# A change to a kernel

A Trainium2 kernel in raw Bass. Each change is traced through the code before it is run; then its result is given, and at the end why.

## The kernel

This version passes the check below. Parts that the changes do not touch are left out, as marked.

~~~python
from contextlib import ExitStack
import concourse.bass as bass
from concourse import mybir
P = 128
ALU = mybir.AluOpType
# ... lines 6 to 18 stand in the diff
    H1, H2 = w1.shape[1], w2.shape[1]
    M1, M2 = H1 // P, H2 // P
    PAIRS = N * (N - 1) // 2
    R = 2 * P
    ROUNDS = B // R
    assert D == P and B % (2 * R) == 0 and w1.shape[0] == 2 * D + PAIRS and N == VECTORS
    PASSES = ROUNDS // 2
    Q = 4
    UNITS = 2
    QS = P // (UNITS * Q)
    COLS = 15
    JG = -(-COLS // Q)
    count = [min(JG, COLS - g * JG) for g in range(Q)]
# ... lines 32 to 38 stand in the diff
    SLOT = 64
    assert QS * SLOT == 2 * 512 and PAIR <= SLOT
    NR = N - len(SPREAD)
    groups = [list(range(a, min(a + 4, NR))) for a in range(0, NR, 4)]
    NG = len(groups)
    X = len(SPREAD)
    V = tables[SPREAD[0] - 1].shape[0]
    KP = 125
    KH = 4
# ... lines 48 to 59 stand in the diff
        def ps(name, shape):
            return ctx.enter_context(nc.psum_tensor(name, shape, F32))
# ... lines 62 to 102 stand in the diff
        def split_count(n):
            return PIECES.index(n) + 1
        def piece(n, hi):
            if n < X:
                return (t_hi if hi else t_lo)[0:KP, T0[n]:T0[n + 1]].rearrange("p t d -> p (t d)")
            a, b = W_PIECES[n - X]
# ... lines 109 to 135 stand in the diff
        pads_zero = sem("pads_zero")
        dense_w_in = sem("dense_w_in")
        mlp_w_in = sem("mlp_w_in")
        dense_w_sum = sem("dense_w_sum")
        x_hi_made = sem("x_hi_made")
        x_lo_made = sem("x_lo_made")
        idx_in = [sem(f"idx_in{v}") for v in range(4)]
        dense_in = [sem(f"dense_in{u}") for u in range(2)]
        gathered = [[sem(f"gathered{u}_{k}") for k in range(NG)] for u in range(2)]
        tiles_begun = sem("tiles_begun")
        weights_left = sem("weights_left")
        pauses_begun = sem("pauses_begun")
        pauses_made = sem("pauses_made")
# ... lines 149 to 155 stand in the diff
        dots_done = sem("dots_done")
        inter_by_act = sem("inter_by_act")
        inter_by_dve = sem("inter_by_dve")
        quadrants_begun = sem("quadrants_begun")
        h1_done = sem("h1_done")
        relu1_done = sem("relu1_done")
        h2_done = sem("h2_done")
# ... lines 163 to 169 stand in the diff
            return isinstance(i, int)
        def items_made(i, r, k=0):
# ... lines 172 to 181 stand in the diff
                step((i, 1), (i, 0))
                step((i + 1, 0), (i, 1))
            last_step(PASSES - 1)
        block = ctx.enter_context(nc.Block())
        @block.sync
        def _(sp):
            def load_idx(i, v):
                sp.dma_start(idx[v][:], ids[bass.ds(i * (4 * P) + v * P, P), :]).then_inc(idx_in[v], 16)
            def load_dense(i, v):
                u = v % 2
                sp.dma_start(rows[u][:, 0, :], dense[bass.ds(i * (4 * P) + v * P, P), :]).then_inc(dense_in[u], 16)
            def load_table(n):
# ... lines 194 to 201 stand in the diff
                    load_dense(0, n)
                    load_idx(0, n + 1)
            load_idx(0, 3)
# ... lines 205 to 232 stand in the diff
            def pause(i, v, n):
                if static(i) and i == 0 and v == 0 and n == 0:
                    pool.wait_ge(ident_made, 1)
                else:
                    pool.wait_ge(pauses_made, i * (4 * PAUSES) + v * PAUSES + n)
                pool.sem_inc(pauses_begun, 1)
                pool.memset(unread, 0.0).then_inc(pauses_made, 1)
            def gather_tile(i, v, first):
                pool.wait_ge(idx_in[v], i * 16 + 16)
                pool.wait_ge(transposed, i * (4 * NG) + groups_of(v - 1))
                pool.sem_inc(tiles_begun, 1)
                for k, group in enumerate(groups):
                    for s in group:
                        if s == NR - 8 and first and v == 1:
                            pool.wait_ge(lo_made, split_count(DENSE_W))
                            pool.sem_inc(weights_left, 1)
                        if ORDER[s]:
# ... lines 250 to 262 stand in the diff
            pool.memset(ident[:], 1.0).then_inc(ident_set, 1)
            pool.wait_ge(ident_set, 1)
            pool.affine_select(out=ident[:], in_=ident[:], compare_op=ALU.is_equal, fill=0.0, base=0,
                               pattern=[[-1, P]], channel_multiplier=1).then_inc(ident_made, 1)
            for v in range(4):
                gather_tile(0, v, True)
            with pool.Fori(0, PASSES - 1) as i:
# ... lines 270 to 272 left out
        def _(pe):
            def transpose_rows(i, v, ks):
                u = v % 2
                for k in ks:
                    group = groups[k]
                    kk = v * NG + k
                    n_gathers = len([s for s in group if ORDER[s]])
                    pe.wait_ge(gathered[u][k], i * (32 * n_gathers) + (v // 2 + 1) * 16 * n_gathers)
                    if k == 0:
                        pe.wait_ge(dense_in[u], i * 32 + (v // 2 + 1) * 16)
                    freed = vecs_by_dve if kk % 2 else vecs_by_act
                    pe.wait_ge(freed, i * (2 * NG) + kk // 2 + 1)
# ... lines 285 to 291 stand in the diff
                    end = (v + 1) * NG
                    pe.wait_ge(vecs_by_act, i * (2 * NG) + (end + 1) // 2 + 1)
                    pe.wait_ge(vecs_by_dve, i * (2 * NG) + end // 2 + 1)
                    if v % 2 == 0:
                        pe.wait_ge(fetched, items_made(i, v // 2))
# ... lines 297 to 345 stand in the diff
                        pe.wait_ge(relu1_done, i * (2 * M1) + r * M1 + m - 1)
                    for at in range(3 * (JG + 1)):
                        if at < 2 * (JG + 1):
                            jj, w, x = at // 2, (w_hi, w_lo)[at % 2], x_hi
# ... lines 350 to 356 stand in the diff
            def layer2(i, r, m):
                if m == 0:
                    pe.wait_ge(mlp_w_in, 64)
                    pe.wait_ge(relu1_done, i * (2 * M1) + (r + 1) * M1)
                for k in range(M1):
                    last = pe.matmul(mlp_ps[m], w2_sb[:, k, m * P:(m + 1) * P], h1_sb[:, k, :],
                                     start=(k == 0), stop=(k == M1 - 1))
                last.then_inc(h2_done, 1)
            def layer3(i, r):
                pe.wait_ge(relu2_done, i * (2 * M2) + (r + 1) * M2)
                for k in range(M2):
                    last = pe.matmul(mlp_ps[0][0:1], w3_sb[:, k:k + 1], h2_sb[:, k, :],
# ... lines 369 to 423 stand in the diff
                transpose_rows(i, 2, range(NG))
                layer1(i, 0, 0)
                dots(i, 2, 0)
                layer1(i, 0, 1, 2)
                dots(i, 2, 1)
                transpose_rows(i, 3, (0, 1))
                layer1(i, 0, 3)
                transpose_rows(i, 3, (2,))
                layer2(i, 0, 0)
                layer2(i, 0, 1)
                transpose_rows(i, 3, (3, 4))
                dots(i, 3, 0)
                layer3(i, 0)
                dots(i, 3, 1)
                layer1(i, 1, *range(M1))
                layer2(i, 1, 0)
                layer2(i, 1, 1)
                layer3(i, 1)
            passes(pe, step, last_step)
        def copy_vecs(eng, copy, i, v, k, done):
            kk = v * NG + k
            a, n = groups[k][0], len(groups[k])
            eng.wait_ge(transposed, i * (4 * NG) + groups_of(0) + kk + 1)
            copy(vecs[v // 2][:, v % 2, :, a:a + n],
                 vec_ps[kk % 2][:, 0:n * P].rearrange("p (f b) -> p b f", f=n)).then_inc(done, 1)
        def products_of(q, a, n):
            o = q % 2 * N
            return dots_ps[q * 32:q * 32 + N, :, o + a:o + a + n].rearrange("p s j -> p j s")
        def inter_of(u, q, g, a, n):
            return inter[g * 32:g * 32 + N, a:a + n, u * (Q * QS) + q * QS:u * (Q * QS) + (q + 1) * QS]
        def in_turn(x):
# ... lines 455 to 467 stand in the diff
                if n == DENSE_W:
                    act.wait_ge(dense_w_sum, 1)
                nc.scalar.copy(piece(n, True), staged_piece(n)).then_inc(hi_made, 1)
            def take_vectors(i, v, *ks):
                for k in ks:
# ... lines 473 to 492 stand in the diff
                        act.wait_ge(mlp_w_in, 64)
                    act.wait_ge(h1_done, i * (2 * M1) + r * M1 + m + 1)
                    nc.scalar.activation(h1_sb[:, m, :], mlp_ps[m % 2], ACT.Relu,
                                         bias=b1_sb[:, m:m + 1]).then_inc(relu1_done, 1)
            def rectify2(i, r, *ms):
                for m in ms:
                    act.wait_ge(h2_done, i * (2 * M2) + r * M2 + M2)
                    nc.scalar.activation(h2_sb[:, m, :], mlp_ps[m], ACT.Relu,
                                         bias=b2_sb[:, m:m + 1]).then_inc(relu2_done, 1)
            def step(now, prev):
                i, r = now
# ... lines 504 to 552 stand in the diff
                take_products(i, 2, 0)
                rectify1(i, 0, 1, 2)
                take_products(i, 2, 1)
                take_vectors(i, 3, 1)
                rectify1(i, 0, 3)
                split_input(i, 2)
                rectify2(i, 0, 0, 1)
                take_vectors(i, 3, 3)
                take_products(i, 3, 0)
                take_products(i, 3, 1)
                split_input(i, 3)
                rectify1(i, 1, *range(M1))
                rectify2(i, 1, 0, 1)
# ... lines 566 to 598 stand in the diff
                dve.tensor_tensor(piece(n, False), staged_piece(n), piece(n, True).bitcast(F32),
                                  ALU.subtract).then_inc(lo_made, 1)
            def make_mask():
                dve.wait_ge(mask_begun, 1)
                dve.tensor_copy(mask_f, mask_i).then_inc(mask_steps, 1)
                dve.wait_ge(mask_steps, 1)
                for g in range(Q):
                    mine = slice(g * 32, (g + 1) * 32)
                    dve.tensor_scalar(mask_f[mine], mask_f[mine], -float(g * (32 + JG) + SECOND // 2), None,
                                      ALU.add).then_inc(mask_steps, 1)
                dve.wait_ge(mask_steps, Q + 1)
                dve.tensor_tensor(mask_f, mask_f, mask_f, ALU.mult).then_inc(mask_steps, 1)
                dve.wait_ge(mask_steps, Q + 2)
                dve.tensor_scalar(mask[:], mask_f, 40.0, None, ALU.is_gt).then_inc(mask_steps, 1)
                dve.wait_ge(mask_steps, Q + 3)
                dve.memset(inter[:], 0.0).then_inc(pads_zero, 1)
                dve.memset(vecs[0][:, :, :, N:], 0.0).then_inc(pads_zero, 1)
            def sum_dense_weights():
                dve.wait_ge(dense_w_in, 16)
                dve.wait_ge(staged[DENSE_W], 16)
                dense_part = staged_piece(DENSE_W)
                dve.tensor_tensor(dense_part, dense_part, w_dense2, ALU.add).then_inc(dense_w_sum, 1)
            def take_vectors(i, v, *ks):
                for k in ks:
                    assert (v * NG + k) % 2 == 1
# ... lines 624 to 630 stand in the diff
                        dve.copy_predicated(
                            inter_of(u, q, g, a, n),
# ... lines 633 to 691 stand in the diff
                take_vectors(i, 2, 1, 3)
                merge_products(i, 2, 0)
                merge_products(i, 2, 1)
                take_vectors(i, 3, 0, 2)
                split_input(i, 2)
                take_vectors(i, 3, 4)
                merge_products(i, 3, 0)
                keep_y(i, 0)
                merge_products(i, 3, 1)
                split_input(i, 3)
                keep_y(i, 1)
            passes(dve, step, last_step)
TABLES = [f"tbl_{f}" for f in range(26)]
INPUTS = ["r_dense_features", "ids", *TABLES, "W_top1", "b_top1", "W_top2", "b_top2", "W_top3"]
def columns_of_pairs():
    pairs = {}
    for c in range(15):
        for i in range(VECTORS):
            if 0 < (i - c) % VECTORS <= 13:
                pairs[i, c] = c
            elif 1 <= c <= 12 and i != c + 14:
                pairs[i, c] = c + 14
    assert len({frozenset(p) for p in ((i, j) for (i, _), j in pairs.items())}) == len(pairs) == 351
    return pairs
def lay_out_w1(w1):
    import numpy as np
    n, d = VECTORS, 128
    laid = np.zeros((128, 5, w1.shape[1]), w1.dtype)
    for (i, c), j in columns_of_pairs().items():
        g, jj = divmod(c, 4)
        a, b = sorted((ORDER[i], ORDER[j]))
        laid[32 * g + i, jj] = w1[d + a * n - a * (a + 1) // 2 + b - a - 1]
    laid[:, 4] = w1[:d]
    return laid.reshape(128, -1)
def kernel(**inputs):
    import numpy as np
    import concourse.bacc as bacc
    from concourse.bass_utils import run_bass_kernel_spmd
# ... lines 730 to 743 stand in the diff
~~~

## The check

Each version is built for the chip and then run in the instruction-level simulator with its race detector on. The run must end, and the outputs must be finite and agree with the reference within bounds. A version can fail by a data race, a semaphore race, a deadlock, NaN or inf, wrong values, a read of memory that it has not written, or a refusal by the build. The simulator fills memory that was never written with NaN and refuses most reads of bytes that still belong to an earlier tile.

## Change 1, to the kernel above

~~~diff
--- before.py
+++ after.py
@@ -6,13 +6,12 @@
 ACT = mybir.ActivationFunctionType
 F32 = mybir.dt.float32
 I32 = mybir.dt.int32
-F16 = mybir.dt.float16
 U32 = mybir.dt.uint32
 F32R = mybir.dt.float32r
 VECTORS = 27
-SPREAD = (1, 5, 6, 9, 14, 18, 24, 26, 2)
+SPREAD = (1, 5, 6, 9, 14, 18, 24, 26, 2, 8)
 ORDER = [f for f in range(VECTORS) if f not in SPREAD] + list(SPREAD)
-def dlrm_tower(nc, dense, ids, ids_spread_rows, tables, w1, w1_laid, b1, w2, b2, w3, out):
+def dlrm_tower(nc, dense, ids, ids_by_item, tables, w1, w1_laid, b1, w2, b2, w3, out):
     B, D = dense.shape
     F = len(tables)
     N = F + 1
@@ -32,7 +31,7 @@
     SECOND = 14
     merged = [(max(1, g * JG), min(12, g * JG + JG - 1) - max(1, g * JG) + 1) for g in range(Q)]
     PER_UNIT = Q * Q
-    NA, ND = UNITS * PER_UNIT + 1, UNITS * PER_UNIT
+    NA = ND = UNITS * PER_UNIT
     U = UNITS * 2
     NP = 32
     PAIR = 2 * N
@@ -48,12 +47,13 @@
     KT = [tables[f - 1].shape[0] // KP for f in SPREAD]
     T0 = [sum(KT[:n]) for n in range(X + 1)]
     LONG, SHORT = max(KT), min(KT)
-    assert all(tables[f - 1].shape[0] == KP * KT[n] and KT[n] in (LONG, SHORT) for n, f in enumerate(SPREAD))
-    assert KP * LONG <= 2048
-    halves = [-(-kt // KH) for kt in KT]
-    H0 = [sum(halves[:n]) for n in range(X + 1)]
+    assert all(tables[f - 1].shape[0] == KP * KT[n] for n, f in enumerate(SPREAD))
+    PARTS = [{8: ((0, 4), (4, 4)), 10: ((0, 3), (3, 3), (6, 2), (8, 2))}[kt] for kt in KT]
+    H0 = [sum(len(p) for p in PARTS[:n]) for n in range(X + 1)]
     H = H0[X]
-    assert X == 9 and NG == 5 and halves == [2] * 8 + [3]
+    RING = 3
+    NB = 2
+    assert X == 10 and NG == 5 and H % RING == 0 and X % NB == 0
     with ExitStack() as ctx:
         def sb(name, shape, dt=F32):
             return ctx.enter_context(nc.sbuf_tensor(name, shape, dt))
@@ -62,41 +62,37 @@
         def sem(name):
             return ctx.enter_context(nc.semaphore(name))
         ident = sb("ident", [P, P])
-        idx = [sb(f"idx{v}", [P, F], I32) for v in range(4)]
+        idx_sb = sb("idx_sb", [P, 4, NR - 1], I32)
+        idx = [idx_sb[:, v] for v in range(4)]
         rows = [sb(f"rows{u}", [P, NR, D]) for u in range(2)]
         vecs = [sb(f"vecs{s}", [P, 2, P, NP]) for s in range(2)]
-        inter = sb("inter", [P, JG + 1, P])
+        inter = sb("inter", [P, JG, P])
         x_hi = sb("x_hi", [P, JG + 1, R], F32R)
         x_lo = sb("x_lo", [P, JG + 1, R], F32R)
         w_hi = sb("w_hi", [P, JG + 1, H1], F32R)
         w_lo = sb("w_lo", [P, JG + 1, H1], F32R)
         w2_sb = sb("w2_sb", [P, M1, H2])
-        w3_sb = sb("w3_sb", [P, M2])
-        b1_sb = sb("b1_sb", [P, M1])
-        b2_sb = sb("b2_sb", [P, M2])
+        small = sb("small", [P, M1 + 2 * M2])
+        b1_sb, b2_sb, w3_sb = small[:, 0:M1], small[:, M1:M1 + M2], small[:, M1 + M2:]
         h1_sb = sb("h1_sb", [P, M1, R])
         h2_sb = h1_sb[:, 0:M2, :]
         w_dense1 = rows[1][:, NR - 8:NR - 4, :].rearrange("p s d -> p (s d)")
         w_dense2 = rows[1][:, NR - 4:NR, :].rearrange("p s d -> p (s d)")
         assert H1 == 4 * D
-        ids_wide = sb("ids_wide", [P, 2 * B], F16)
-        ids_i = ids_wide[32:32 + X].bitcast(I32)
-        y_sb = ids_wide[32:33].bitcast(F32)
-        ids_t = ids_wide[0:X, 0:B + R]
-        pick = ids_wide[0:X, B + R:B + R + X * P].rearrange("p (k q) -> p k q", q=P)
-        unread = ids_wide[64:P, 0:8 * P].bitcast(F32)
-        pick_f = vecs[0][:].rearrange("p t b n -> p (t b n)")[0:X, 0:X * P].rearrange("p (k q) -> p k q", q=P)
+        ids_sb = sb("ids_sb", [P, NB, R], I32)
+        y_wide = sb("y_wide", [P, 2 * R])
+        y_sb = y_wide[0:1].rearrange("p (r n) -> p r n", r=2)
+        unread = y_wide[64:P]
         row_of_i = [inter[:, n, 0:kt].bitcast(I32) for n, kt in enumerate((LONG, SHORT))]
         mask_i = inter[:, 2, 0:JG].bitcast(I32)
         mask_f = inter[:, 3, 0:JG]
-        row_of = {kt: sb(f"row_of{kt}", [P, kt]) for kt in (LONG, SHORT)}
         t_hi = sb("t_hi", [P, T0[X], D], F32R)
         t_lo = sb("t_lo", [P, T0[X], D], F32R)
         mask = sb("mask", [P, JG], I32)
-        onehot = [[sb(f"onehot{b}_{h}", [P, KH, R], F32R) for h in range(2)] for b in range(2)]
+        onehot = [sb(f"onehot{n}", [P, KH, R], F32R) for n in range(RING)]
         W_PIECES = ((0, 2), (4, 5), (2, 4))
         FIRST_W, DENSE_W, LAST_W = range(X, X + 3)
-        PIECES = [0, 1, 2, 3, 4, 5, DENSE_W, 6, 7, 8, FIRST_W, LAST_W]
+        PIECES = [0, 1, 2, 3, 4, 5, DENSE_W, *range(6, X), FIRST_W, LAST_W]
         N_PIECES = X + len(W_PIECES)
         SIZE = SHORT * D
         assert 8 * SIZE <= 2 * P * NP and SIZE == 2 * H1 == M1 * R and sorted(PIECES) == list(range(N_PIECES))
@@ -109,27 +105,24 @@
             return (w_hi if hi else w_lo)[:, a:b, :].rearrange("p j n -> p (j n)")
         def staged_piece(n):
             if n < X:
-                at = n % 8 * SIZE
+                at = (n if n < 8 else (n - 8) * 2) * SIZE
                 return vecs[1][:].rearrange("p t b n -> p (t b n)")[0:KP, at:at + KT[n] * D]
             if n == DENSE_W:
                 return w_dense1
             return h1_sb[:].rearrange("p m r -> p (m r)")
         vec_ps = [ps(f"vec_ps{k}", [P, 512]) for k in range(2)]
         dots_ps = ps("dots_ps", [P, QS, SLOT])
-        ids_ps = ps("ids_ps", [P, 512])[:, 0:R]
+        row_ps = ps("row_ps", [P, 512])
+        row_of = {LONG: row_ps[:, 0:LONG], SHORT: row_ps[:, LONG:LONG + SHORT]}
         fetch_ps = ps("fetch_ps", [P, 512])[:, 0:R]
         mlp_ps = [ps(f"mlp_ps{m}", [P, 512])[:, 0:R] for m in range(2)]
         ident_set = sem("ident_set")
         ident_made = sem("ident_made")
-        picks_zero = sem("picks_zero")
-        picks_made = sem("picks_made")
-        picks_cast = sem("picks_cast")
         rows_counted = sem("rows_counted")
         rows_cast = sem("rows_cast")
+        ids_in = [sem(f"ids_in{n}") for n in range(NB)]
         mask_begun = sem("mask_begun")
         mask_steps = sem("mask_steps")
-        ids_in = sem("ids_in")
-        ids_cast = sem("ids_cast")
         staged = [sem(f"staged{n}") for n in range(N_PIECES)]
         hi_made = sem("hi_made")
         lo_made = sem("lo_made")
@@ -149,7 +142,6 @@
         transposed = sem("transposed")
         vecs_by_act = sem("vecs_by_act")
         vecs_by_dve = sem("vecs_by_dve")
-        ids_spread = sem("ids_spread")
         compared = sem("compared")
         onehot_used = sem("onehot_used")
         fetched = sem("fetched")
@@ -163,7 +155,8 @@
         relu2_done = sem("relu2_done")
         y_done = sem("y_done")
         y_kept = sem("y_kept")
-        out_written = sem("out_written")
+        y_free = sem("y_free")
+        out_written = [sem(f"out_written{r}") for r in range(2)]
         def groups_of(tiles):
             return (tiles + 2) * NG
         def static(i):
@@ -172,10 +165,10 @@
             return i * (2 * X) + (r + 1) * X + k
         def halves_made(i, r, k=0):
             return i * (2 * H) + (r + 1) * H + H0[k]
-        def buffer(k, h):
-            return onehot[(k + h // 2) % 2][h % 2]
-        def blocks_of(k, h):
-            return range(h * KH, min(h * KH + KH, KT[k]))
+        def part_buffer(k, h):
+            return onehot[(H0[k] + h) % RING]
+        def ids_count(i, r, k):
+            return i * (2 * (X // NB) * 16) + ((r + 1) * (X // NB) + k // NB + 1) * 16
         def passes(eng, step, last_step):
             step((0, 0), None)
             with eng.Fori(0, PASSES - 1) as i:
@@ -194,8 +187,17 @@
                 src = tables[SPREAD[n] - 1].rearrange("(p t) d -> p (t d)", t=KT[n])
                 for a, b in ((0, 112), (112, KP)):
                     sp.dma_start(staged_piece(n)[a:b], src[a:b]).then_inc(staged[n], 16)
+            def load_ids(i, r, k):
+                r, k = r + k // X, k % X
+                if not (static(i) and i == 0 and r == -1 and k < NB):
+                    done = halves_made(i, r) + H0[k - NB + 1] if k >= NB else halves_made(i, r) - H + H0[X + k - NB + 1]
+                    sp.wait_ge(compared, done)
+                sp.dma_start(ids_sb[0:KP, k % NB, :],
+                             ids_by_item[k:k + 1, bass.ds((i * 2 + r + 1) * R, R)].to_broadcast([KP, R])).then_inc(
+                    ids_in[k % NB], 16)
             load_idx(0, 0)
-            sp.dma_start(ids_i[:], ids_spread_rows).then_inc(ids_in, 16)
+            for k in range(NB):
+                load_ids(0, -1, k)
             for n in range(8):
                 load_table(n)
                 if n < 2:
@@ -205,28 +207,45 @@
             sp.dma_start(staged_piece(DENSE_W), w1_laid[:, 4 * H1:5 * H1]).then_inc(staged[DENSE_W], 16)
             sp.dma_start(w_dense2, w1[D + PAIRS:2 * D + PAIRS, :]).then_inc(dense_w_in, 16)
             sp.dma_start(staged_piece(FIRST_W), w1_laid[:, 0:2 * H1]).then_inc(staged[FIRST_W], 16)
-            sp.wait_ge(lo_made, split_count(1))
-            load_table(8)
+            for k in range(NB, X + NB):
+                load_ids(0, -1, k)
+                for n in range(8, X):
+                    if k == n - 3:
+                        sp.wait_ge(lo_made, split_count((n - 8) * 2 + 1))
+                        load_table(n)
             with nc.allow_non_contiguous_dma(reason="a few hundred numbers, once"):
-                sp.dma_start(b1_sb[:], b1.rearrange("(m p) -> p m", p=P)).then_inc(mlp_w_in, 16)
-                sp.dma_start(b2_sb[:], b2.rearrange("(m p) -> p m", p=P)).then_inc(mlp_w_in, 16)
-                sp.dma_start(w3_sb[:], w3.rearrange("(m p) o -> p (m o)", p=P)).then_inc(mlp_w_in, 16)
+                sp.dma_start(b1_sb, b1.rearrange("(m p) -> p m", p=P)).then_inc(mlp_w_in, 16)
+                sp.dma_start(b2_sb, b2.rearrange("(m p) -> p m", p=P)).then_inc(mlp_w_in, 16)
+                sp.dma_start(w3_sb, w3.rearrange("(m p) o -> p (m o)", p=P)).then_inc(mlp_w_in, 16)
             sp.dma_start(w2_sb[:], w2.rearrange("(m p) n -> p m n", p=P)).then_inc(mlp_w_in, 16)
             sp.wait_ge(lo_made, split_count(FIRST_W))
             sp.dma_start(staged_piece(LAST_W), w1_laid[:, 2 * H1:4 * H1]).then_inc(staged[LAST_W], 16)
-            def refill(i, v, more):
+            def refill(i, v):
                 sp.wait_ge(transposed, i * (4 * NG) + groups_of(v + 1))
                 load_dense(*((i, v + 2) if v < 2 else (i + 1, v - 2)))
-                if more:
-                    load_idx(i + 1, v)
-            with sp.Fori(0, PASSES - 1) as i:
-                for v in range(4):
-                    refill(i, v, True)
-            for v in range(2):
-                refill(PASSES - 1, v, False)
-            sp.wait_ge(y_kept, ROUNDS)
-            sp.dma_start(out.rearrange("t o -> o t"), y_sb[:]).then_inc(out_written, 16)
-            sp.wait_ge(out_written, 16)
+                load_idx(i + 1, v)
+            def write_y(i, r):
+                sp.wait_ge(y_kept, i * 2 + r + 1)
+                sp.dma_start(out[bass.ds((i * 2 + r) * R, R), :].rearrange("t o -> o t"), y_sb[:, r, :]).then_inc(
+                    out_written[r], 16)
+            def step(now, prev):
+                i, r = now
+                for k in range(NB, X + NB):
+                    load_ids(i, r, k)
+                    if k == 4:
+                        refill(i, r * 2)
+                    if k == 6:
+                        refill(i, r * 2 + 1)
+                if prev:
+                    write_y(*prev)
+            def last_step(i):
+                write_y(i, 0)
+                write_y(i, 1)
+            for r in range(2):
+                sp.sem_inc(out_written[r], 16)
+            passes(sp, step, last_step)
+            for r in range(2):
+                sp.wait_ge(out_written[r], 16 + 16 * PASSES)
         @block.gpsimd
         def _(pool):
             PAUSES = NR - 1
@@ -250,13 +269,9 @@
                             f = ORDER[s]
                             nc.gpsimd.indirect_dma_start(
                                 out=rows[v % 2][:, s, :], out_offset=None, in_=tables[f - 1][:, :],
-                                in_offset=bass.IndirectOffsetOnAxis(ap=idx[v][:, f - 1:f].bitcast(U32), axis=0),
+                                in_offset=bass.IndirectOffsetOnAxis(ap=idx[v][:, s - 1:s].bitcast(U32), axis=0),
                             ).then_inc(gathered[v % 2][k], 16)
                             pause(i, v, s - 1)
-            pool.memset(pick_f[:], 0.0).then_inc(picks_zero, 1)
-            pool.wait_ge(picks_zero, 1)
-            pool.affine_select(out=pick_f[:], in_=pick_f[:], compare_op=ALU.not_equal, fill=1.0, base=0,
-                               pattern=[[-1, X], [0, P]], channel_multiplier=1).then_inc(picks_made, 1)
             for n, kt in enumerate((LONG, SHORT)):
                 pool.iota(row_of_i[n], pattern=[[1, kt]], base=0, channel_multiplier=kt).then_inc(rows_counted, 1)
             pool.iota(mask_i, pattern=[[-1, JG]], base=0, channel_multiplier=1).then_inc(mask_begun, 1)
@@ -285,7 +300,7 @@
                     for n, s in enumerate(group):
                         last = pe.transpose(vec_ps[kk % 2][:, n * P:(n + 1) * P], rows[u][:, s, :], ident[:])
                     last.then_inc(transposed, 1)
-            def dots(i, v, u, spread=None):
+            def dots(i, v, u):
                 vs = vecs[v // 2][:, v % 2]
                 first = static(i) and i == 0 and v == 0
                 if u == 0:
@@ -297,49 +312,33 @@
                     if first:
                         pe.wait_ge(pads_zero, 2)
                 if not (first and u == 0):
-                    pe.wait_ge(inter_by_act, i * (4 * NA) + v * NA + u * (1 + PER_UNIT))
+                    pe.wait_ge(inter_by_act, i * (4 * NA) + v * NA + u * PER_UNIT)
                     pe.wait_ge(inter_by_dve, i * (4 * ND) + v * ND + u * PER_UNIT)
                 for h in range(2):
-                    if h and spread:
-                        pe.wait_ge(compared, spread[2])
                     for n in range(QS):
                         b = u * UNITS * 2 * QS + h * 2 * QS + n * 2
                         last = pe.matmul(dots_ps[h * 64:h * 64 + 64, n, 0:PAIR],
                                          vs[:, b:b + 2, :].rearrange("p b f -> p (b f)"), vs[:, b:b + 2, 0:N],
                                          start=True, stop=True)
-                        if h and spread and n == 0:
-                            spread_ids(*spread[:2])
                     last.then_inc(dots_done, 1)
-            def spread_ids(round_, k):
-                pe.matmul(ids_ps, pick[:, k, :], ids_t[:, bass.ds(round_ * R, R)],
-                          start=True, stop=True).then_inc(ids_spread, 1)
-            def fetch(k, items, halves_before, spread=None):
-                for h in range(halves[k]):
-                    pe.wait_ge(compared, halves_before + h + 1)
-                    if h == 0:
-                        if not (static(items) and items == 0):
-                            pe.wait_ge(fetched, items)
-                    if h == halves[k] - 1 and spread:
-                        pe.wait_ge(compared, spread[2])
-                    for n, t in enumerate(blocks_of(k, h)):
+            def fetch(i, r, k):
+                items, before = items_made(i, r, k), halves_made(i, r, k)
+                for h, (a, n) in enumerate(PARTS[k]):
+                    pe.wait_ge(compared, before + h + 1)
+                    if h == 0 and not (static(items) and items == 0):
+                        pe.wait_ge(fetched, items)
+                    for t in range(a, a + n):
                         for part in (t_hi, t_lo):
-                            last = pe.matmul(fetch_ps, part[0:KP, T0[k] + t, :], buffer(k, h)[0:KP, n, :],
+                            last = pe.matmul(fetch_ps, part[0:KP, T0[k] + t, :], part_buffer(k, h)[0:KP, t - a, :],
                                              start=(t == 0 and part is t_hi),
                                              stop=(t == KT[k] - 1 and part is t_lo))
-                            if spread and h == halves[k] - 1 and n == 0 and part is t_hi:
-                                spread_ids(*spread[:2])
                     last.then_inc(onehot_used, 1)
-            def spread_of(i, r, k):
-                return i * 2 + r + 1 + k // X, k % X, halves_made(i, r + k // X, k % X)
-            def fetch_item(i, r, k):
-                spread = {0: 1, 1: 3, 3: 4, 4: 6, 6: 8, 8: 9}
-                fetch(k, items_made(i, r, k), halves_made(i, r, k), spread_of(i, r, spread[k]) if k in spread else None)
             def layer1(i, r, *ms):
-                tiles = i * 4 + (r + 1) * 2
+                parts = i * 8 + (r + 1) * 4
                 for m in ms:
                     if m == 0:
                         pe.wait_ge(lo_made, N_PIECES)
-                        pe.wait_ge(x_hi_made, tiles)
+                        pe.wait_ge(x_hi_made, parts)
                         if not (static(i) and i == 0 and r == 0):
                             pe.wait_ge(y_kept, i * 2 + r)
                     elif m >= 2:
@@ -350,7 +349,7 @@
                         else:
                             jj, w, x = at - 2 * (JG + 1), w_hi, x_lo
                             if m == 0 and jj == 0:
-                                pe.wait_ge(x_lo_made, tiles)
+                                pe.wait_ge(x_lo_made, parts)
                         last = pe.matmul(mlp_ps[m % 2], w[:, jj, m * P:(m + 1) * P], x[:, jj, :],
                                          start=(at == 0), stop=(at == 3 * (JG + 1) - 1))
                     last.then_inc(h1_done, 1)
@@ -369,55 +368,50 @@
                                      start=(k == 0), stop=(k == M2 - 1))
                 last.then_inc(y_done, 1)
             pe.sem_inc(transposed, groups_of(0))
-            pe.wait_ge(picks_cast, 1)
-            pe.wait_ge(ids_cast, 1)
-            spread_ids(0, 0)
             def step(now, prev):
                 i, r = now
                 v = r * 2
                 if prev:
                     transpose_rows(i, v, (0, 1))
-                    fetch_item(i, r, 0)
+                    fetch(i, r, 0)
                     transpose_rows(i, v, (2, 3, 4))
                     layer1(*prev, 0)
                 else:
                     for k in range(X):
-                        pe.wait_ge(compared, H0[k + 1])
-                        if k == X - 1:
-                            pe.wait_ge(ids_cast, 2)
-                        spread_ids((k + 1) // X, (k + 1) % X)
                         pe.wait_ge(lo_made, split_count(k))
-                        fetch(k, k, H0[k])
+                        fetch(0, -1, k)
                         if k == 4:
                             pe.wait_ge(ident_made, 1)
-                        if k >= 4:
+                        if 4 <= k < 9:
                             transpose_rows(i, v, (k - 4,))
-                    fetch_item(i, r, 0)
-                dots(i, v, 0, spread_of(i, r, 2))
-                fetch_item(i, r, 1)
+                    fetch(i, r, 0)
+                dots(i, v, 0)
+                fetch(i, r, 1)
                 if prev:
                     layer1(*prev, 1)
                     layer1(*prev, 2)
                 else:
                     transpose_rows(i, v + 1, (0, 1))
-                fetch_item(i, r, 2)
+                fetch(i, r, 2)
                 dots(i, v, 1)
                 if prev:
                     transpose_rows(i, v + 1, (0, 1))
+                fetch(i, r, 3)
+                if prev:
                     layer1(*prev, 3)
                 transpose_rows(i, v + 1, (2, 3, 4))
-                fetch_item(i, r, 3)
-                dots(i, v + 1, 0, spread_of(i, r, 5))
-                fetch_item(i, r, 4)
+                fetch(i, r, 4)
+                dots(i, v + 1, 0)
+                fetch(i, r, 5)
                 if prev:
                     layer2(*prev, 0)
-                fetch_item(i, r, 5)
-                dots(i, v + 1, 1, spread_of(i, r, 7))
-                fetch_item(i, r, 6)
+                fetch(i, r, 6)
+                dots(i, v + 1, 1)
+                fetch(i, r, 7)
                 if prev:
                     layer2(*prev, 1)
-                fetch_item(i, r, 7)
-                fetch_item(i, r, 8)
+                fetch(i, r, 8)
+                fetch(i, r, 9)
                 if prev:
                     layer3(*prev)
             def last_step(i):
@@ -455,13 +449,11 @@
             return x.rearrange("p (h s two) -> p h two s", two=2, s=QS)
         @block.scalar
         def _(act):
-            def copy_fetched(slot, k, halves_used):
-                act.wait_ge(onehot_used, halves_used)
-                nc.scalar.copy(vecs[slot][:, :, :, NR + k],
-                               fetch_ps.rearrange("p (t b) -> p t b", t=2)).then_inc(fetched, 1)
-            def copy_items(i, r, *ks):
+            def copy_fetched(i, r, *ks):
                 for k in ks:
-                    copy_fetched((r + 1) % 2, k, halves_made(i, r, k) + halves[k])
+                    act.wait_ge(onehot_used, halves_made(i, r, k) + len(PARTS[k]))
+                    nc.scalar.copy(vecs[(r + 1) % 2][:, :, :, NR + k],
+                                   fetch_ps.rearrange("p (t b) -> p t b", t=2)).then_inc(fetched, 1)
             act.sem_inc(vecs_by_act, 1)
             def split(n):
                 act.wait_ge(staged[n], 32 if n < X else 16)
@@ -473,20 +465,20 @@
                     assert (v * NG + k) % 2 == 0
                     copy_vecs(act, nc.scalar.copy, i, v, k, vecs_by_act)
             def take_products(i, v, u):
-                if u == 0:
-                    if not (static(i) and i == 0 and v == 0):
-                        act.wait_ge(x_lo_made, i * 4 + v)
-                    nc.scalar.copy(inter[:, JG, :].rearrange("p (h two s) -> p h two s", two=2, s=QS),
-                                   in_turn(vecs[v // 2][:, v % 2, :, 0])).then_inc(inter_by_act, 1)
+                if u == 0 and not (static(i) and i == 0 and v == 0):
+                    act.wait_ge(x_lo_made, i * 8 + v * 2)
                 for q in range(Q):
                     act.wait_ge(dots_done, i * (8 * UNITS) + v * 2 * UNITS + u * 2 + q // 2 + 1)
                     for g in range(Q):
                         nc.scalar.copy(inter_of(u, q, g, 0, count[g]),
                                        products_of(q, g * JG, count[g])).then_inc(inter_by_act, 1)
             def split_input(i, v):
+                mine = slice((v % 2) * P, (v % 2 + 1) * P)
+                nc.scalar.copy(x_hi[:, JG, mine].rearrange("p (h two s) -> p h two s", two=2, s=QS),
+                               in_turn(vecs[v // 2][:, v % 2, :, 0])).then_inc(x_hi_made, 1)
                 act.wait_ge(inter_by_act, i * (4 * NA) + (v + 1) * NA)
                 act.wait_ge(inter_by_dve, i * (4 * ND) + (v + 1) * ND)
-                nc.scalar.copy(x_hi[:, :, (v % 2) * P:(v % 2 + 1) * P], inter[:]).then_inc(x_hi_made, 1)
+                nc.scalar.copy(x_hi[:, 0:JG, mine], inter[:]).then_inc(x_hi_made, 1)
             def rectify1(i, r, *ms):
                 for m in ms:
                     if m == 0:
@@ -504,49 +496,49 @@
                 v = r * 2
                 if prev:
                     take_vectors(i, v, 0)
-                    copy_items(i, r, 0)
+                    copy_fetched(i, r, 0)
                     take_vectors(i, v, 2, 4)
                     rectify1(*prev, 0)
                 else:
                     for n in range(2):
                         split(n)
                     for n in range(X):
-                        copy_fetched(0, n, H0[n + 1])
+                        copy_fetched(0, -1, n)
                         if n + 2 < X:
                             if n + 2 == 6:
                                 split(DENSE_W)
                             split(n + 2)
-                        if n in (4, 6):
+                        if n in (4, 6, 8):
                             take_vectors(i, v, n - 4)
-                    take_vectors(i, v, 4)
                     split(FIRST_W)
-                    copy_items(i, r, 0)
+                    copy_fetched(i, r, 0)
                     act.wait_ge(pads_zero, 1)
                 take_products(i, v, 0)
-                copy_items(i, r, 1)
+                copy_fetched(i, r, 1)
                 if prev:
                     rectify1(*prev, 1, 2)
                 else:
                     take_vectors(i, v + 1, 1)
-                copy_items(i, r, 2)
+                copy_fetched(i, r, 2)
                 take_products(i, v, 1)
                 if prev:
                     take_vectors(i, v + 1, 1)
-                    rectify1(*prev, 3)
                 else:
                     split(LAST_W)
+                copy_fetched(i, r, 3)
+                if prev:
+                    rectify1(*prev, 3)
                 split_input(i, v)
                 take_vectors(i, v + 1, 3)
-                copy_items(i, r, 3)
+                copy_fetched(i, r, 4)
                 take_products(i, v + 1, 0)
-                copy_items(i, r, 4)
-                copy_items(i, r, 5)
+                copy_fetched(i, r, 5, 6)
                 take_products(i, v + 1, 1)
-                copy_items(i, r, 6)
+                copy_fetched(i, r, 7)
                 if prev:
                     rectify2(*prev, 0, 1)
                 split_input(i, v + 1)
-                copy_items(i, r, 7, 8)
+                copy_fetched(i, r, 8, 9)
             def last_step(i):
                 take_vectors(i, 2, 0, 2, 4)
                 rectify1(i, 0, 0)
@@ -566,33 +558,23 @@
             passes(act, step, last_step)
         @block.vector
         def _(dve):
-            def compare(k, items, halves_before):
-                kt = KT[k]
-                for h in range(halves[k]):
+            def compare(i, r, k, first=0, last=None):
+                r, k = r + k // X, k % X
+                before = halves_made(i, r, k)
+                for h, (a, n) in list(enumerate(PARTS[k]))[first:last]:
                     if h == 0:
-                        dve.wait_ge(ids_spread, items + 1)
-                    if h == 2:
-                        dve.wait_ge(onehot_used, halves_before - 1)
-                    elif not (static(items) and items < 2):
-                        dve.wait_ge(onehot_used, halves_before + h - (2 if k == 0 or (k, h) == (1, 0) else 3))
-                    n = len(blocks_of(k, h))
+                        dve.wait_ge(ids_in[k % NB], ids_count(i, r, k))
+                    if not (static(before) and before + h < RING):
+                        dve.wait_ge(onehot_used, before + h - RING + 1)
                     dve.tensor_tensor(
-                        buffer(k, h)[0:KP, 0:n],
-                        ids_ps[0:KP].rearrange("p (o r) -> p o r", o=1).to_broadcast([KP, n, R]),
-                        row_of[kt][0:KP, h * KH:h * KH + n].rearrange("p (t o) -> p t o", o=1).to_broadcast([KP, n, R]),
+                        part_buffer(k, h)[0:KP, 0:n],
+                        ids_sb[0:KP, k % NB, :].rearrange("p (o r) -> p o r", o=1).to_broadcast([KP, n, R]),
+                        row_of[KT[k]][0:KP, a:a + n].rearrange("p (t o) -> p t o", o=1).to_broadcast([KP, n, R]),
                         ALU.is_equal).then_inc(compared, 1)
-            def compare_items(i, r, *ks):
-                for k in ks:
-                    compare(k % X, items_made(i, r, k), halves_made(i, r + k // X, k % X))
             dve.sem_inc(vecs_by_dve, 1)
             dve.wait_ge(rows_counted, 2)
             for n, kt in enumerate((LONG, SHORT)):
-                dve.tensor_copy(row_of[kt][:], row_of_i[n]).then_inc(rows_cast, 1)
-            dve.wait_ge(picks_made, 1)
-            dve.tensor_copy(pick, pick_f).then_inc(picks_cast, 1)
-            dve.memset(ids_t[:, B:], 0.0)
-            dve.wait_ge(ids_in, 16)
-            dve.tensor_copy(ids_t[:, 0:R], ids_i[:, 0:R]).then_inc(ids_cast, 1)
+                dve.tensor_copy(row_of[kt], row_of_i[n]).then_inc(rows_cast, 1)
             dve.wait_ge(rows_cast, 2)
             def split(n):
                 dve.wait_ge(hi_made, split_count(n))
@@ -624,7 +606,7 @@
                     copy_vecs(dve, dve.tensor_copy, i, v, k, vecs_by_dve)
             def merge_products(i, v, u):
                 for q in range(Q):
-                    dve.wait_ge(inter_by_act, i * (4 * NA) + v * NA + 1 + u * PER_UNIT + (q + 1) * Q)
+                    dve.wait_ge(inter_by_act, i * (4 * NA) + v * NA + u * PER_UNIT + (q + 1) * Q)
                     dve.sem_inc(quadrants_begun, 1)
                     for g, (c, n) in enumerate(merged):
                         a = c - g * JG
@@ -633,59 +615,73 @@
                             mask[g * 32:g * 32 + N, a:a + n].rearrange("p (j s) -> p j s", s=1).to_broadcast([N, n, QS]),
                             products_of(q, c + SECOND, n)).then_inc(inter_by_dve, 1)
             def split_input(i, v):
-                dve.wait_ge(x_hi_made, i * 4 + v + 1)
                 mine = slice((v % 2) * P, (v % 2 + 1) * P)
-                dve.tensor_tensor(x_lo[:, :, mine], inter[:], x_hi[:, :, mine].bitcast(F32),
+                dve.wait_ge(x_hi_made, i * 8 + v * 2 + 1)
+                turned = [x[:, JG, mine].rearrange("p (h two s) -> p h two s", two=2, s=QS) for x in (x_hi, x_lo)]
+                dve.tensor_tensor(turned[1], in_turn(vecs[v // 2][:, v % 2, :, 0]), turned[0].bitcast(F32),
+                                  ALU.subtract).then_inc(x_lo_made, 1)
+                dve.wait_ge(x_hi_made, i * 8 + v * 2 + 2)
+                dve.tensor_tensor(x_lo[:, 0:JG, mine], inter[:], x_hi[:, 0:JG, mine].bitcast(F32),
                                   ALU.subtract).then_inc(x_lo_made, 1)
             def keep_y(i, r):
                 dve.wait_ge(y_done, i * 2 + r + 1)
-                dve.tensor_copy(in_turn(y_sb[:, bass.ds((i * 2 + r) * R, R)]),
+                dve.wait_ge(out_written[r], i * 16 + 16)
+                dve.sem_inc(y_free, 1)
+                dve.tensor_copy(in_turn(y_sb[:, r, :]),
                                 mlp_ps[0][0:1].rearrange("p (h two s) -> p h two s", two=2, s=QS)).then_inc(y_kept, 1)
             def step(now, prev):
                 i, r = now
                 v = r * 2
                 if prev:
                     take_vectors(i, v, 1, 3)
-                    compare_items(i, r, 1, 2)
+                    compare(i, r, 1)
+                    compare(i, r, 2, 0, 1)
                 else:
-                    compare(0, 0, 0)
+                    compare(0, -1, 0)
                     make_mask()
-                    dve.tensor_copy(ids_t[:, R:B], ids_i[:, R:B]).then_inc(ids_cast, 1)
                     for k in range(X):
                         if k == 5:
                             sum_dense_weights()
                         if k == 6:
                             split(DENSE_W)
                         split(k)
+                        compare(0, -1, k, 2)
                         if k + 1 < X:
-                            compare(k + 1, k + 1, H0[k + 1])
-                        if k == 6:
-                            take_vectors(i, v, 1)
+                            compare(0, -1, k + 1, 0, 2)
+                        if k in (6, 8):
+                            take_vectors(i, v, k - 5)
                     dve.wait_ge(lo_made, split_count(X - 1))
                     dve.memset(vecs[1][:, :, :, N:], 0.0)
-                    compare_items(i, r, 0)
-                    take_vectors(i, v, 3)
-                    compare_items(i, r, 1, 2)
+                    compare(i, r, 0)
+                    compare(i, r, 1)
                     split(FIRST_W)
+                    compare(i, r, 2, 0, 1)
                 merge_products(i, v, 0)
                 if not prev:
                     take_vectors(i, v + 1, 0)
-                compare_items(i, r, 3)
+                compare(i, r, 2, 1)
+                compare(i, r, 3)
+                compare(i, r, 4, 0, 1)
                 merge_products(i, v, 1)
                 if prev:
                     take_vectors(i, v + 1, 0)
                 else:
                     split(LAST_W)
+                compare(i, r, 4, 1)
                 take_vectors(i, v + 1, 2)
                 split_input(i, v)
                 take_vectors(i, v + 1, 4)
-                compare_items(i, r, 4, 5)
+                compare(i, r, 5)
+                compare(i, r, 6, 0, 1)
                 merge_products(i, v + 1, 0)
-                compare_items(i, r, 6, 7)
+                compare(i, r, 6, 1)
+                compare(i, r, 7)
+                compare(i, r, 8, 0, 1)
                 merge_products(i, v + 1, 1)
-                compare_items(i, r, 8)
+                compare(i, r, 8, 1)
+                compare(i, r, 9)
+                compare(i, r, 10)
                 split_input(i, v + 1)
-                compare_items(i, r, 9)
                 if prev:
                     keep_y(*prev)
             def last_step(i):
@@ -730,14 +726,17 @@
     nc = bacc.Bacc("TRN2", target_bir_lowering=False, num_devices=1, dynamic_dma_scratch_size=2048)
     given = {name: np.ascontiguousarray(inputs[name]) for name in INPUTS}
     given["W_top1_laid"] = lay_out_w1(given["W_top1"])
-    given["ids_spread"] = np.ascontiguousarray(given["ids"][:, [f - 1 for f in SPREAD]].T)
+    ids = given["ids"]
+    given["ids"] = np.concatenate([ids, ids[:256]])[:, [f - 1 for f in ORDER[1:VECTORS - len(SPREAD)]]]
+    given["ids_by_item"] = np.concatenate([ids, ids[:256]])[:, [f - 1 for f in SPREAD]].T
+    given = {name: np.ascontiguousarray(a) for name, a in given.items()}
     arrays, aps = {}, {}
     for name, a in given.items():
         arrays[f"in_{name}"] = a
         aps[name] = nc.dram_tensor(f"in_{name}", a.shape, mybir.dt.from_np(a.dtype), kind="ExternalInput").ap()
     batch = aps["r_dense_features"].shape[0]
     out = nc.dram_tensor("out", (batch, 1), F32, kind="ExternalOutput").ap()
-    dlrm_tower(nc, aps["r_dense_features"], aps["ids"], aps["ids_spread"], [aps[t] for t in TABLES], aps["W_top1"],
+    dlrm_tower(nc, aps["r_dense_features"], aps["ids"], aps["ids_by_item"], [aps[t] for t in TABLES], aps["W_top1"],
                aps["W_top1_laid"], aps["b_top1"], aps["W_top2"], aps["b_top2"], aps["W_top3"], out)
     r = run_bass_kernel_spmd(nc, [arrays], core_ids=[0])
     return r.results[0]["out"]
~~~

### Trace

1. Hunks in order.
- `SPREAD` gains table 8: X=10, NR=17; `NA = ND = 32`.
- `PARTS`, `H0`, `RING = 3`, `NB = 2`.
- SBUF: `idx_sb`, `inter` without row JG, `small`, `ids_sb`, `y_wide`, three `onehot`, longer `t_hi`/`t_lo`.
- `staged_piece` offsets; `row_of` moves to PSUM `row_ps`; semaphores `ids_in[2]`, `out_written[2]`, `y_free`.
- `part_buffer`, `ids_count`.
- SP: `load_ids`, `refill`, `write_y`.
- Pool: index column `s - 1`, picks removed.
- PE: spread matmuls removed, new `fetch`, `parts` counts, new order.
- ACT: two-part `split_input`, new order.
- DVE: new `compare`, `split_input`, `keep_y`.
- Host: padded, reordered ids.

2. Constants. Groups are 4,4,4,4,1, so NG=5. Table 8's size is not printed; `H % RING == 0` needs KT=10. Then H0 = 0,2,…,16,20,24 and T0[X]=84. With KT=8, H=22 would fail the assert.

3. Space, bytes per partition: vecs 65536, rows 17408, x 10240, w 20480, w2 4096, h1 4096, tables 86016, onehot 12288, inter, ids_sb and y_wide 2048 each, ident 512, idx 256, small 32, mask 16. Sum 227120. The Trainium skill, "SBUF — State Buffer", gives 224 KiB; less the 2048 scratch that is 227328, leaving at most 208 bytes for padding. PSUM: 2+2+1+1+2 = 8 banks.

4. Operands. `row_of` gets an fp32 write from DVE after `rows_counted` 2, and `dve.wait_ge(rows_cast, 2)` precedes the first compare. The compare has one PSUM input and one int32 SBUF input, converted to fp32, exact for these ids. Only DVE touches `row_ps`, so no second engine enters that bank. `memset(inter[:])` follows the read of `row_of_i`. `unread` takes partitions 64 to 127, `y_sb` partition 0.

5. Ids ring. Can load k overwrite slot k%2 while item k-2 is read? It waits `compared >= halves_made + H0[k-1]`. Prologue: k=2 waits 2, k=10 waits 24-24+H0[9]=20, k=11 waits 24, the ends of items 0, 8 and 9. `ids_count(0,-1,0)`=16; `compare(i,1,10)` waits 160i+256, which is 2i+3 rounds of 80 plus 16. One load per semaphore is outstanding, because the next waits for compares that follow this wait. The last columns start at 2·PASSES·R = B, inside the 256 padded entries. `load_idx(PASSES, 0)` and `(PASSES, 1)` read rows B to B+255, also padded.

6. Onehot ring. Part j writes buffer j%3 after `onehot_used >= j-2`, so part j-3 is consumed: j=3 waits 1, j=24 waits 22. PE waits `compared >= j+1`. Parts of 3,3,2,2 cover t=0 to 9, with `start` at t=0 and `stop` at t=9.

7. Staging. Table 8 covers elements 0 to 1279 (slots 0,1), loaded after `lo_made` 2. Table 9 covers 2048 to 3327 (slots 2,3), after `lo_made` 4. ACT's first write to `vecs[1]`, `copy_fetched(0,0,0)`, follows `compare(0,0,0)`, which follows `dve.wait_ge(lo_made, split_count(X - 1))`.

8. Does the prologue cycle? `compare(k+1,0,2)` waits `onehot_used` 2k+1 (for k=8 it is 19), needing `split(k)`, just issued, and `fetched` k. ACT's `split(8)` at n=6 needs SP past load 5 (`compared` 8); `split(9)` needs load 6 (`compared` 10). Both are reached earlier. The group 3 transpose needs DVE's take at k=6, group 4 needs ACT's at n=6. SP waits `lo_made` 12 before loading item 2, and DVE issues `split(FIRST_W)` ahead of `compare(i, r, 2, 0, 1)`. Every wait points backwards.

9. Steady step, counts relative to the round.
- Parts 5 to 8 wait 3 to 6, from fetches 1 and 2, ahead of `dots(i, v, 1)`.
- Part 9 waits 7; fetch 3 precedes the transposes that DVE's next take needs.
- Parts 10 to 12 wait 8 to 10; fetch 4 needs `fetched` +4, copied before ACT's `split_input`.
- Parts 17 to 19 wait 15 to 17; fetch 8 needs ACT's copy of item 7.
- Parts 22 and 23 wait 20 and 21; fetch 9 needs copy 8, behind ACT's `split_input(i, v + 1)`, whose `inter_by_dve` count is complete after `merge_products(i, v + 1, 1)`.
- SP's refill at k=6 waits for tile v+1's transposes, which need only items up to 3 and takes issued before `compare(i, r, 5)`.
No cycle appears.

10. The new unguarded copy into `x_hi[:, JG, mine]`. Its neighbours on ACT: `rectify1(*prev, 3)` has waited for all four `h1_done`, so layer 1 has finished with `x_hi` and `x_lo`; `last_step` has the same order. Its source, column 0 of `vecs`, is covered by `take_products` waiting `dots_done`, after PE's waits on `vecs_by_act` and `vecs_by_dve`. Counts are two per tile: `layer1(0,0)` waits 4, `take_products` of tile 1 waits `x_lo_made` 2, the `inter` subtraction of tile 0.

11. DVE now reads column 0 of `vecs` too. Is the rewrite four tiles later ordered? ACT waits `x_lo_made` at the next tile; for odd tiles the chain runs on through `inter_by_act`, PE and `transposed` to DVE's write. The next step's `copy_fetched` writes column 17 of the same tensor unordered with this read, but different bytes. PE's `inter_by_act` waits are 0+16, 32, 48; the merge waits 4, 8, 12, 16: consistent with NA=32.

12. Output. `keep_y(0,r)` waits 16, met only by `sp.sem_inc(out_written[r], 16)`, since `write_y(0,r)` waits `y_kept`, raised after that wait. `keep_y(1,r)` waits 32, the end of that DMA. Each r is written PASSES times, matching `16 + 16 * PASSES`. The Trainium skill, "DMA: Bandwidth & Descriptors", says a DMA semaphore must be 0 at first DMA use; here it holds 16. The increment is ordered before both the DMA and the wait, so counts stay exact, yet a refusal is possible.

13. Tail. The last item-1 load and `load_idx(PASSES, 0/1)` are never waited on. Nothing reads or rewrites their targets afterwards. Whether the block's end drains them, the Trainium skill does not say.

14. Index column `s - 1` matches `ORDER[1:17]`, 16 columns on both sides; `lay_out_w1` reads the same `ORDER`. The removed pick, `ids_cast` and `ids_spread` waits guarded only removed buffers and the removed uses of `pick_f`, a view of `vecs[0]`.

15. Weighing. No fault is certain on the printed lines. Possible ones, by order met: the small SBUF margin or table 8's size at build, then the preset `out_written`, then the unwaited tail DMAs. The riskiest new access is ACT's write of `x_hi[:, JG, mine]`, closed by `act.wait_ge(h1_done, ...)` in `rectify1(*prev, 3)`. The forecast is a pass.

Verdict before the run: it passes the check (chance of passing: 64 in 100).

### Result

The version failed with a semaphore race.

~~~text
SemaphoreRace: The program ends on core 0 but no engine of the core is ordered after these semaphore increments. Wait for each on core 0 before the program ends (a plain Pool drain also waits for Pool's own DMAs):
  semaphore $105 ids_in1: SP (I-403) (incremented it to 656)
  semaphore $130 idx_in1: SP (I-361) (incremented it to 80)
~~~

## Trying a fix

Step 13 found this. `ids_in1` at 656 is item 1's last load, `ids_count(PASSES - 1, 0, X + 1)`, while compares stop at 640. `idx_in1` at 80 is `load_idx(PASSES, 1)`, so PASSES is 4. SP needs final waits, also on the sibling semaphores.

~~~diff
--- before.py
+++ after.py
@@ -247,4 +247,6 @@
             for r in range(2):
                 sp.wait_ge(out_written[r], 16 + 16 * PASSES)
+                sp.wait_ge(idx_in[r], 16 + 16 * PASSES)
+                sp.wait_ge(ids_in[r], ids_count(PASSES - 1, 0, X + r))
         @block.gpsimd
         def _(pool):
~~~

Each `ids_in` gets 6 prologue loads and 5 in each of 7 steps, 41 · 16 = 656; `idx_in[0]` and `idx_in[1]` get 5 loads, 80. The waits equal these totals, so SP ends after the named increments and cannot hang, all loads having been issued earlier. Both numbers agree with the message. The remaining risk is a wrong value that the race report hid, which seems small. Chance of passing: 90 in 100.

The patched version passed the check.

The run confirms that waiting for each semaphore's final count ends the race and that the outputs agree; the patched version was not run on a chip. The patch cures the fault and keeps the whole change, its surplus prefetches included. The waits on `idx_in[0]` and `ids_in[0]` go beyond the message, and no run tested them alone. The try's "SP needs final waits, also on the sibling semaphores" is too strong: for `ids_in[0]`, DVE's `compare(i, r, 10)` in the last step already waits for 656, and the message does not name `idx_in[0]`. Leaving out the last loads, as `if more:` did for the index loads, could be another mend; no run tried it.

## Why change 1 failed

The rule comes from the message: before the program ends, some engine must be ordered after each DMA's semaphore increment.

Before the change, `if more:` and `refill(PASSES - 1, v, False)` kept index loads from running past the last pass, and SP ended by waiting on its last DMA. The new closing `out_written` waits do not cover the prefetches: the Trainium skill, "DMA: Bandwidth & Descriptors", states that completion is not first-in-first-out per issuing engine.

The trace in hindsight. Step 13 found the lines: "The last item-1 load and `load_idx(PASSES, 0/1)` are never waited on." It then left open "Whether the block's end drains them". It tested only the data side (no later reader or writer) and in effect assumed that an unwaited increment is tolerated.

Step 15 then said "No fault is certain on the printed lines" and listed this last, by order met, among the possible ones. That is the deciding false step: the missing waits are missing on every schedule.

The printed code showed the hazard. The diff removes the `if more:` guard, whose effect was to avoid an unconsumed final load, and no step listed that removal. Comparing the final count with the highest wait gives a gap of one load, 16, on `ids_in[1]` and on `idx_in[1]`. The same gap stands on `idx_in[0]`, which the message does not name, so a gap is a place to look and not yet a fault. The highest wait on `idx_in` rests on the body of Pool's loop, which is left out above; the message bears it out for `idx_in[1]`.

The other suspects, the SBUF margin and the preset `out_written`, stand unchanged in the patched version, which passes.

To carry over. When a change removes the last-trip guard from a prefetch, or prefetches past the last consumer into padded input, compare each DMA semaphore's final count with the highest wait on it. A gap is an increment that may have nothing ordered after it when the program ends.
